# A change to a kernel

A Trainium2 kernel in raw Bass. Each change is traced through the code before it is run; then its result is given, and at the end why.

## The inputs

From the reference program:

~~~python
kernel_name = 'mk_macaron_d2_jaxref_r8_58c84e'
~~~

The reference program's inputs, by name, type and shape:

~~~text
L0_attn_x: float32 [32, 256, 128]
L0_attn_W_qkv: float32 [384, 128]
L0_attn_b_qkv: float32 [384]
L0_ffn_router_w: float32 [128, 8]
L0_ffn_w1: float32 [8, 128, 512]
L0_ffn_b1: float32 [8, 512]
L0_ffn_w2: float32 [8, 512, 128]
L0_ffn_b2: float32 [8, 128]
L0_ffn_gamma: float32 [8, 128]
L0_ffn_beta: float32 [8, 128]
L1_attn_w_q: float32 [128, 1024]
L1_attn_w_k: float32 [128, 1024]
L1_attn_w_v: float32 [128, 1024]
L1_attn_w_o: float32 [1024, 128]
L1_attn_rel_bias_table: float32 [32, 16]
L1_ffn_w_gate: float32 [352, 128]
L1_ffn_w_up: float32 [352, 128]
L1_ffn_w_down: float32 [128, 352]
~~~

## The kernel

This version passes the check below. Parts that the changes do not touch are left out, as marked.

~~~python
from contextlib import ExitStack
import math
import numpy as np
import concourse.bass as bass
import concourse.mybir as mybir
F32 = mybir.dt.float32
F16 = mybir.dt.float16
I32 = mybir.dt.int32
U32 = mybir.dt.uint32
ALU = mybir.AluOpType
ACT = mybir.ActivationFunctionType
AX = mybir.AxisListType
P = 128
D = 128
SEQ = 256
# ... lines 16 to 19 left out
GROUPS = TILES // GT
GN = GT * P
SEQ_TILES = SEQ // P
GROUP_SEQS = GN // SEQ
# ... lines 24 to 42 left out
    def sb(self, name, shape, dtype=F32):
        return self.stack.enter_context(self.nc.sbuf_tensor(self.prefix + name, shape, dtype))
    def ps(self, name, shape, dtype=F32):
        return self.stack.enter_context(self.nc.psum_tensor(self.prefix + name, shape, dtype))
    def sem(self, name):
        self.sems.append(self.stack.enter_context(self.nc.semaphore(self.prefix + name)))
        return self.sems[-1]
class Chain:
    def __init__(self, eng, sem):
        self.eng, self.sem, self.n = eng, sem, 0
# ... lines 53 to 72 left out
        self.rows, self.eps = rows, eps
# ... lines 74 to 80 left out
        for part in range(first_part, self.PARTS):
# ... lines 82 to 123 left out
        zT = m.sb("zT", [P, GN])
        qT = m.sb("qT", [P, GN])
        kT = m.sb("kT", [P, GN])
        val = m.sb("val", [P, GT, D])
# ... lines 128 to 137 left out
        o_ps = m.ps("o_ps", [P, GT, D])
# ... lines 139 to 143 left out
        q_done, k_done, v_done = m.sem("q_done"), m.sem("k_done"), m.sem("v_done")
# ... lines 145 to 284 left out
TOP_K = 2
# ... lines 286 to 291 left out
STEP = 8
STEPS = TILES // STEP
SET = 2
SET_TILES = SET * BLOCK_TILES
SETS = -(-(TOKENS * TOP_K // BLOCK_ROWS + EXPERTS - 1) // (2 * SET)) * 2
# ... lines 297 to 301 left out
RING = 4
# ... lines 303 to 323 left out
def route_tokens(nc, name, x_res, ident, a, w, dram_rows, scattered, stream):
    with ExitStack() as stack:
# ... lines 326 to 332 left out
        before = m.sb("before", [P, P], F16)
        ones = m.sb("ones", [P, P], F16)
# ... lines 335 to 338 left out
        zT = m.sb("zT", [P, STEP * P])
# ... lines 340 to 351 left out
        target = [m.sb(f"target{b}", [P, STEP, TOP_K], U32) for b in range(2)]
# ... lines 353 to 378 left out
        def step_pairs(eng, pair, behind_first=None):
# ... lines 380 to 415 left out
        def _(v):
# ... lines 417 to 454 left out
            def pair(j):
# ... lines 456 to 505 left out
        def _(act):
            def normalise(j, s):
# ... lines 508 to 511 left out
                for r in range(STEP):
                    ins = act.activation(z[s][:, r:r + 1, 0, 0:D], x_res[:, bass.ds(i * STEP + r, 1), :], ACT.Identity,
                                         bias=shift[:, r:r + 1], scale=ln.rstd[:, r:r + 1])
# ... lines 515 to 521 left out
            def pair(j):
# ... lines 523 to 537 left out
        def _(pe):
# ... lines 539 to 559 left out
            def pair(j):
# ... lines 561 to 569 left out
        def _(pool):
            def pair(j):
# ... lines 572 to 584 left out
def run_experts(nc, name, ident, w, dram_rows, dram_results, returned):
    with ExitStack() as stack:
        m = Memory(nc, stack, name)
        z = [m.sb(f"z{b}", [P, SET_TILES, ROW]) for b in range(RING)]
        slot = [m.sb(f"slot{b}", [P, SET_TILES], U32) for b in range(RING)]
# ... lines 590 to 597 left out
        result = [m.sb(f"result{b}", [P, SET_TILES, D]) for b in range(2)]
# ... lines 599 to 601 left out
        o_ps = [m.ps(f"o_ps{b}", [P, SET_TILES, D]) for b in range(2)]
# ... lines 603 to 621 left out
        def early(n, first):
            return isinstance(n, int) and n < first
# ... lines 624 to 674 left out
        def _(pe):
# ... lines 676 to 709 left out
            pair = experts(mybir.EngineType.PE, 1, 2)
# ... lines 711 to 713 left out
            for n in range(SETS):
                following, pair = pair[:SET], pair[SET:]
                for b in range(SET):
# ... lines 717 to 721 left out
                    if b == 0 and not pair and n + 2 < SETS:
                        pair = experts(mybir.EngineType.PE, n + 2, min(2, SETS - n - 2))
                now = following
        @block.scalar
        def _(act):
# ... lines 727 to 731 left out
            def hidden(n, b, e):
                for half in range(HALVES):
                    act.wait_ge(h_done, (n * SET + b) * HALVES + (half + 1))
                    for c in range(half * 2, half * 2 + 2):
                        ins = act.activation(hT[:, b, c, :], h_ps[half][:, c % 2, :], ACT.Gelu, scale=1.0 / (EXPERT_Z_SCALE * W1_SCALE),
                                             bias=w["b1"][:, bass.ds(e, 1), c])
                    ins.then_inc(h_ready, 1)
            def pair(j):
# ... lines 740 to 863 left out
class Combine:
    HALVES = 2
    HALF = GT // HALVES
# ... lines 867 to 875 left out
    def load(self, sp, i, first):
        for h in range(self.HALVES):
# ... lines 878 to 883 left out
            rows = self.HALF * TOP_K
# ... lines 885 to 892 left out
    def weigh_second(self, act, i, first=0):
# ... lines 894 to 900 left out
    def add_first(self, v, i, first=0):
# ... lines 902 to 909 left out
    def add_second(self, eng, i, first=0):
# ... lines 911 to 916 left out
    def add(self, v, i, first=0):
# ... lines 918 to 937 left out
        self.scale = mem.sb(name + "_scale", [P, self.blocks])
        self.inverse = mem.sb(name + "_inverse", [P, self.blocks])
# ... lines 940 to 970 left out
class Fp4Stream:
    def __init__(self, mem, name, width, peak):
        self.width, self.blocks, self.peak = width, width // FP4_BLOCK, peak
        self.raised = mem.sb(name + "_raised", [P, self.blocks])
        self.scale = mem.sb(name + "_scale", [P, self.blocks])
        self.inverse = mem.sb(name + "_inverse", [P, self.blocks])
# ... lines 977 to 983 left out
        return v.tensor_reduce(self.peak, self.blocked(src), AX.X, ALU.max, apply_absolute_value=True)
# ... lines 985 to 990 left out
    def invert(self, v):
        return v.reciprocal(self.inverse[:], self.raised[:])
    def divide(self, eng, src, part=0, parts=1):
        at, size, blocks = self.width // parts * part, self.width // parts, self.blocks // parts
        inverse = self.inverse[:, part * blocks:(part + 1) * blocks]
        return eng.tensor_tensor(self.blocked(self.ratio[:, at:at + size]), self.blocked(src[:, at:at + size]),
                                 self.per_block(inverse, blocks), ALU.mult)
    def size(self, act, sized, part=0, parts=1):
        at, size = self.width // parts * part, self.width // parts
        return act.activation(sized, self.ratio[:, at:at + size], ACT.Abs, scale=STEP_SCALE)
    def round_up(self, v, sized, part=0, parts=1):
        at, size = self.width // parts * part, self.width // parts
        return v.scalar_tensor_tensor(self.steps[:, at:at + size], sized, ROUND, self.ratio[:, at:at + size], ALU.max, ALU.add)
    def round_back(self, v, sized, part=0, parts=1):
        at, size = self.width // parts * part, self.width // parts
        steps = self.steps[:, at:at + size]
        return v.scalar_tensor_tensor(steps, sized, ROUND, steps, ALU.max, ALU.subtract, reverse1=True)
    def rescale(self, eng, out):
        return eng.tensor_tensor(self.blocked(out), self.blocked(self.steps[:]), self.per_block(self.scale[:], self.blocks), ALU.mult)
class Fp4Weights:
# ... lines 1011 to 1013 left out
        self.w_up_gate, self.w_down, self.ident, self.a = w_up_gate, w_down, ident, a
        self.rows = m.sb("rows", [P, self.HALVES + INNER])
# ... lines 1016 to 1019 left out
    def load(self, sp):
        sp.wait_ge(self.zeroed, 1)
        for n, w in enumerate((self.a["w_gate"], self.a["w_up"])):
            for c, (at, rows_here) in enumerate(INNER_CHUNKS):
                col = (n * CHUNK_COUNT + c) * P
                sp.dma_start(self.rows[0:rows_here, col:col + P], w[at:at + rows_here, :]).then_inc(self.loaded, 16)
        sp.dma_start(self.rows[:, self.HALVES:self.HALVES + INNER], self.a["w_down"]).then_inc(self.loaded, 16)
    def zero(self, v):
        v.memset(self.rows[:], 0.0).then_inc(self.zeroed, 1)
    def quantise(self, v, chain):
# ... lines 1030 to 1033 left out
        self.quant.rescale(v, self.rows[:]).then_inc(self.quantised, 1)
# ... lines 1035 to 1045 left out
    def keep(self, act):
        act.wait_ge(self.turned, 3)
        for n in range(2):
            act.activation(self.w_up_gate[:, n * INNER:(n + 1) * INNER], self.t_ps[n][:, 0:INNER], ACT.Copy).then_inc(self.kept, 1)
        for c, (_, size) in enumerate(INNER_CHUNKS):
            act.activation(self.w_down[0:size, c, :], self.t_ps[2][0:size, c * P:(c + 1) * P], ACT.Copy).then_inc(self.kept, 1)
        act.wait_ge(self.kept, 2 + CHUNK_COUNT)
RAW_BESIDE_END = (8, 12, 28)
def fp4_ffn(nc, name, x_res, ident, w_up_gate, w_down, ln, raw_there, out_dram, attention):
    with ExitStack() as stack:
# ... lines 1056 to 1069 left out
        o_ps = m.ps("o_ps", [P, GT, D])
# ... lines 1071 to 1099 left out
        def _(v):
            chain = Chain(v, link)
            def z_scales(i):
# ... lines 1103 to 1108 left out
                quant_z.invert(v).then_inc(z_inverted, 1)
# ... lines 1110 to 1121 left out
            def h_scales(i):
# ... lines 1123 to 1125 left out
                quant_h.invert(v).then_inc(h_inverted, 1)
# ... lines 1127 to 1137 left out
            def add_output(i):
                v.wait_ge(o_done, i + 1)
                xg = x_res[:, bass.ds(i * GT, GT), :]
                v.scalar_tensor_tensor(xg, o_ps[:], 0.5, xg, ALU.mult, ALU.add).then_inc(o_free, 1)
# ... lines 1142 to 1215 left out
        def _(act):
            def normalise(i):
                if there(i, -1):
                    act.wait_ge(z_divided, i)
                for r in range(GT):
                    t = bass.ds(i * GT + r, 1)
                    ins = act.activation(z[:, r * D:(r + 1) * D], x_res[:, t, :].rearrange("p t d -> p (t d)"), ACT.Identity,
                                         bias=shift[:, t], scale=ln.rstd[:, t])
# ... lines 1224 to 1237 left out
            def z_turn(i):
# ... lines 1239 to 1241 left out
                act.activation(zqT[:], t_ps[:], ACT.Copy).then_inc(zqT_ready, 1)
# ... lines 1243 to 1247 left out
            def h_turn(i, r):
                act.wait_ge(h_turned, i * GT + (r + 1))
                act.activation(hqT[r % 2][:], t_ps[:, 0:CHUNK_COUNT * P].rearrange("p (c t) -> p c t", t=P),
                               ACT.Copy).then_inc(hqT_ready, 1)
# ... lines 1252 to 1285 left out
            last = GROUPS - 1
# ... lines 1287 to 1295 left out
        def _(pe):
# ... lines 1297 to 1341 left out
            def body(i):
                ahead, behind = there(i, 1), there(i, -1)
# ... lines 1344 to 1368 left out
            last = GROUPS - 1
# ... lines 1370 to 1374 left out
HEADS = 16
D_HEAD = 64
# ... lines 1377 to 1379 left out
QUAD = 4
QUADS = HEADS // QUAD
PROBS = 4
SCORES = 2
TURNS = 4
NEGS = 2
OUTPUTS = 2
# ... lines 1387 to 1399 stand in the diff
GROUP_PAIRS = GROUP_SEQS * HEADS // 2
DISTANCES = 2 * SEQ
class PositionBias:
    def __init__(self, nc, m, bias, a):
        self.bias, self.a = bias, a
        self.vec_dram = nc.dram_tensor("bias_by_distance", (HEADS, DISTANCES), F32, kind="Internal").ap()
# ... lines 1406 to 1418 left out
    def skew(self, sp):
        sp.wait_ge(self.written, 16)
        for t in range(SEQ_TILES):
            src = bass.AP(self.vec_dram.tensor, t * P, [[1, P], [DISTANCES, HEADS], [1, SEQ]])
            sp.dma_start(self.reversed[:, t, :, :], src).then_inc(self.skewed, 16)
# ... lines 1424 to 1426 left out
    def keep(self, act):
        act.wait_ge(self.picked, 1)
        act.activation(self.vec[:], self.vec_ps[0:HEADS, :], ACT.Copy).then_inc(self.kept, 1)
    def turn_round(self, act):
        act.wait_ge(self.skewed, 16 * SEQ_TILES)
        for t in range(SEQ_TILES):
            act.activation(self.bias[:, t, :, :], self.reversed[:, t, :, ::-1], ACT.Copy, scale=SCORE_SCALE).then_inc(self.bias_ready, 1)
        act.wait_ge(self.bias_ready, SEQ_TILES)
# ... lines 1435 to 1497 left out
class AttentionWeights:
# ... lines 1499 to 1502 left out
        self.wo = m.sb("wo", [P, HEADS // 2, D])
        self.loaded = m.sem("attention_loaded")
    def load(self, sp):
        sp.dma_start(self.w[:, Q], self.a["wq"]).then_inc(self.loaded, 16)
        sp.dma_start(self.w[:, K], self.a["wk"]).then_inc(self.loaded, 16)
        sp.dma_start(self.w[:, V], self.a["wv"]).then_inc(self.loaded, 16)
        sp.dma_start(self.wo[:], self.a["wo"]).then_inc(self.loaded, 16)
    def wait(self, eng):
        eng.wait_ge(self.loaded, self.LOADS)
def bias_attention(nc, name, x_res, ident, bias, norms, weights, raw_done):
    with ExitStack() as stack:
        m = Memory(nc, stack, name)
# ... lines 1515 to 1526 stand in the diff
        neg = [m.sb(f"neg{b}", [P, 2, SEQ_TILES, SEQ]) for b in range(NEGS)]
        neg_max = [m.sb(f"neg_max{b}", [P, 2, SEQ_TILES]) for b in range(NEGS)]
        raised = [m.sb(f"raised{b}", [P, 2, SEQ_TILES]) for b in range(NEGS)]
        prob = [m.sb(f"prob{b}", [P, 2, SEQ_TILES, SEQ]) for b in range(PROBS)]
# ... lines 1531 to 1537 stand in the diff
        s_ps = [m.ps(f"s_ps{b}", [P, SEQ_TILES, SEQ]) for b in range(2 * SCORES)]
        o_ps = [m.ps(f"o_ps{b}", [P, 2, SEQ]) for b in range(OUTPUTS)]
# ... lines 1540 to 1552 stand in the diff
        r_done, r_added = ([m.sem(f"r_{key}{b}") for b in range(GROUP_SEQS)] for key in ("done", "added"))
        carried, max_begun, taken = m.sem("carried"), m.sem("max_begun"), m.sem("taken")
        value_ready, ones_ready = m.sem("value_ready"), m.sem("ones_ready")
        block = stack.enter_context(nc.Block())
# ... lines 1557 to 1563 stand in the diff
        def early(i, p, n):
            return isinstance(i, int) and i * GROUP_PAIRS + p < n
        def pair_behind(i, p, n):
            return (i, p + n) if p + n < GROUP_PAIRS else (i + 1, p + n - GROUP_PAIRS)
        def pair_before(i, p, n):
            if p >= n:
                return (i, p - n)
            return None if first_group(i) else (i - 1, p - n + GROUP_PAIRS)
        def nth(i, p):
            return i * GROUP_PAIRS + (p + 1)
        def owner(p):
            return HIGH_BY[p % len(HIGH_BY)]
        def nth_high(i, p):
            rounds, per_round = GROUP_PAIRS // len(HIGH_BY), HIGH_BY.count(owner(p))
            return i * (rounds * per_round) + (p // len(HIGH_BY) * per_round + HIGH_BY[:p % len(HIGH_BY) + 1].count(owner(p)))
        def turn_use(i, p):
            return i * (GROUP_PAIRS // TURNS) + (p // TURNS + 1)
        def qk_use(i, g, n):
            return i * (HEADS // 2) + (g * QUAD_PAIRS + n + 1)
        def v_use(i, g):
            return i * QUADS + (g + 1)
        def place(p):
            return p // QUAD, p % QUAD // QUAD_PAIRS, p % QUAD_PAIRS
# ... lines 1587 to 1596 stand in the diff
            def turn_high(i, p):
                sp.wait_ge(p_high[owner(p)], nth_high(i, p))
                sp.sem_inc(carried, 1)
                if not early(i, p, TURNS):
                    sp.wait_ge(o_done, nth(i, p) - TURNS)
                    sp.sem_inc(carried, 1)
                turn(p, HIGH)
            def turn_low(i, p):
                sp.wait_ge(p_low, nth(i, p))
                sp.sem_inc(carried, 1)
                turn(p, LOW)
            def turn(p, part):
                sp.dma_start_transpose(probT[p % TURNS][:, part].rearrange("p h t c q -> p (h t c) q"),
                                       parts[p % PROBS][:, part].rearrange("p h t n -> p (h t n)")).then_inc(turned[p % TURNS], 16)
            def copy_for_values(i):
# ... lines 1612 to 1618 stand in the diff
                for p in range(GROUP_PAIRS):
                    turn_high(i, p)
                    turn_low(i, p)
                    if p == Z_PAIR and ahead:
                        copy_for_values(i + 1)
# ... lines 1624 to 1628 left out
        def _(v):
            chain = Chain(v, link)
            def biased_max(i, p):
                g, b, n = place(p)
                v.wait_ge(s_done, nth(i, p))
                if not early(i, p, NEGS):
                    v.wait_ge(exp_ready, nth(i, p) - NEGS)
                v.sem_inc(max_begun, 1)
                for h in range(2):
                    for t in range(SEQ_TILES):
                        ins = v.tensor_tensor_reduce(neg[p % NEGS][:, h, t, :], s_ps[p % SCORES * 2 + h][:, t, :], bias[:, t, g * QUAD + n * 2 + h, :],
                                                     -1.0 / SCORE_SCALE, HUGE, ALU.add, ALU.min, neg_max[p % NEGS][:, h, t:t + 1])
                ins.then_inc(max_done, 1)
            def raise_max(i, p):
                v.wait_ge(max_done, nth(i, p))
# ... lines 1644 to 1658 stand in the diff
            def normalise_output(i, p):
                g, b, n = place(p)
                v.wait_ge(wide_kept, nth(i, p))
                if (g, b, n) == (0, 1, 0) and not first_group(i):
                    v.wait_ge(r_done[1], i)
                v.sem_inc(max_begun, 1)
                v.tensor_tensor(outT[b][:, g * QUAD_PAIRS + n, :], o_ps[p % OUTPUTS][:, 0, :], inverse_wide[p % OUTPUTS][:], ALU.mult)\
# ... lines 1666 to 1687 stand in the diff
                v.wait_ge(r_added[1], i + 1)
                v.sem_inc(max_begun, 1)
# ... lines 1690 to 1726 stand in the diff
            norms.raw(v, raw_done, TILES - raw_done, x_res)
            chain.link(v.memset(norms.tmp[:], 0.0))
            norms.statistics(v, chain, None, first_part=1)
            v.scalar_tensor_tensor(shift[:], norms.mv[:, :, 0], -1.0, norms.rstd[:], ALU.mult, ALU.mult).then_inc(stats_ready, 1)
            for of in (Q, K, V):
                v.wait_ge(w_split_high, of + 1)
# ... lines 1733 to 1758 stand in the diff
            def normalise(i):
                for r in range(GT):
# ... lines 1761 to 1776 stand in the diff
                    act.wait_ge(turned[p % TURNS], 32 * (turn_use(i, p) - 1))
# ... lines 1778 to 1812 stand in the diff
            act.wait_ge(stats_ready, 1)
# ... lines 1814 to 1821 stand in the diff
        @block.gpsimd
        def _(pool):
            def high_part(i, p):
                pool.wait_ge(exp_ready, nth(i, p))
                if not early(i, p, PROBS):
# ... lines 1827 to 1833 stand in the diff
                                   parts[p % PROBS][:, HIGH].rearrange("p h t n -> p (h t n)"), ALU.subtract).then_inc(p_low, 1)
            def group(i):
                for p in range(GROUP_PAIRS):
                    if owner(p) == BY_POOL:
                        high_part(i, p)
                    low_part(i, p)
            pool.wait_ge(ones_ready, 1)
            group(0)
            loop_groups(pool, 1, GROUPS, group)
        @block.tensor
        def _(pe):
# ... lines 1845 to 1887 stand in the diff
                    pe.wait_ge(qk_low[of], qk_use(i, g, n))
                if not early(i, p, SCORES):
                    pe.wait_ge(max_done, nth(i, p) - SCORES)
                toks = slice(b * SEQ, (b + 1) * SEQ)
                for t in range(SEQ_TILES):
                    rows = slice(b * SEQ + t * P, b * SEQ + (t + 1) * P)
                    for c, (q_part, k_part) in enumerate(PASSES):
# ... lines 1895 to 1899 left out
            def outputs(i, p):
                g, b, n = place(p)
                pe.wait_ge(v_low[b], v_use(i, g))
                if not early(i, p, OUTPUTS):
                    pe.wait_ge(o_kept, nth(i, p) - OUTPUTS)
                pe.wait_ge(turned[p % TURNS], 32 * turn_use(i, p))
                for c in range(SEQ_TILES):
                    for a, (v_part, p_part) in enumerate(PASSES):
                        for h in range(2):
                            cols = slice((n * 2 + h) * D_HEAD, (n * 2 + h + 1) * D_HEAD)
                            half = slice(h * D_HEAD, (h + 1) * D_HEAD)
                            pe.matmul(o_ps[p % OUTPUTS][half, 0, :].rearrange("p (t q) -> p t q", q=P), val[g % 2][:, v_part, b * SEQ_TILES + c, cols],
                                      probT[p % TURNS][:, p_part, h, :, c, :], start=c == 0 and a == 0,
                                      stop=c + 1 == SEQ_TILES and a + 1 == len(PASSES))
# ... lines 1914 to 1968 stand in the diff
            last = GROUPS - 1
# ... lines 1970 to 1977 stand in the diff
    def __init__(self, m, x_res, ident, x_dram, ident_dram):
        self.x_res, self.ident, self.x_dram, self.ident_dram = x_res, ident, x_dram, ident_dram
        self.ident_in = m.sem("ident_in")
        self.x_in = [m.sem(f"x_in{n}") for n in range(STREAM_PARTS)]
# ... lines 1982 to 1984 left out
    def load_ident(self, eng):
        eng.dma_start(self.ident[:], self.ident_dram).then_inc(self.ident_in, 16)
# ... lines 1987 to 1990 left out
def build(nc, a, out):
    x_dram = a["x"].rearrange("(t p) d -> p t d", p=P)
    out_dram = out.rearrange("(t p) d -> p t d", p=P)
    with ExitStack() as stack:
        m = Memory(nc, stack, "top_", clears=False)
        x_res = m.sb("x_res", [P, TILES, D])
        ident = m.sb("ident", [P, P])
# ... lines 1998 to 2000 left out
        bias = m.sb("bias", [P, SEQ_TILES, HEADS, SEQ])
# ... lines 2002 to 2029 left out
    half, exact = BUCKETS // 2, BUCKETS // 4
# ... lines 2031 to 2078 left out
~~~

## The check

Each version is built for the chip and then run in the instruction-level simulator with its race detector on. The run must end, and the outputs must be finite and agree with the reference within bounds. A version can fail by a data race, a semaphore race, a deadlock, NaN or inf, wrong values, a read of memory that it has not written, or a refusal by the build. The simulator fills memory that was never written with NaN and refuses most reads of bytes that still belong to an earlier tile.

## Change 1, to the kernel above

~~~diff
--- before.py
+++ after.py
@@ -1387,13 +1387,12 @@
 OUTPUT_LAG = 4
 Z_PAIR, RESULT_PAIRS = 10, (2, 6)
 OWNERS = BY_ACT, BY_POOL = range(2)
-HIGH_BY = (BY_ACT, BY_POOL)
+HIGH_BY = (BY_ACT, BY_POOL, BY_POOL, BY_POOL)
 Z_SCALE = 2.0 ** 8
 A_SCALE = 2.0 ** 4
 QK_SCALE = 2.0 ** 5
 VALUE_SCALE = 2.0 ** 4
 PROB_SCALE = 2.0 ** 11
-INVERSE_SCALE = 2.0 ** 19
 SCORE_SCALE = QK_SCALE * QK_SCALE
 QUAD_PAIRS = QUAD // 2
 Q, K, V = range(3)
@@ -1515,12 +1514,11 @@
         w, wo = weights.w, weights.wo
         w_high = m.sb("w_high", [P, 3, HEADS // 2, D], F16)
         w_low = m.sb("w_low", [P, 3, HEADS // 2, D], F16)
-        ident_half = m.sb("ident_half", [P, P], F16)
         z = m.sb("z", [P, GT, D])
         shift = m.sb("shift", [P, TILES])
         zT = m.sb("zT", [P, 2, GN], F16)
         valueT = m.sb("valueT", [P, 2, GN], F16)
-        ones = m.sb("ones", [P, 2, SEQ_TILES])
+        ones = m.sb("ones", [P, 1])
         raises = m.sb("raises", [P, 2, SEQ_TILES])
         qkT = [m.sb(f"qkT{b}", [P, 2, 2, QUAD_PAIRS, GN], F16) for b in range(2)]
         val = [m.sb(f"val{b}", [P, 2, GT, QUAD * D_HEAD], F16) for b in range(2)]
@@ -1531,7 +1529,6 @@
         total = [m.sb(f"total{b}", [P, 2, SEQ_TILES]) for b in range(PROBS)]
         inverse = [m.sb(f"inverse{b}", [P, 2, SEQ_TILES]) for b in range(PROBS)]
         inverse_wide = [m.sb(f"inverse_wide{b}", [P, SEQ]) for b in range(OUTPUTS)]
-        inverse_parts = [m.sb(f"inverse_parts{b}", [P, 2, SEQ_TILES, 2], F16) for b in range(PROBS)]
         parts = [m.sb(f"parts{b}", [P, 2, 2, SEQ_TILES, SEQ], F16) for b in range(PROBS)]
         probT = [m.sb(f"probT{b}", [P, 2, 2, SEQ_TILES, SEQ_TILES, P], F16) for b in range(TURNS)]
         outT = [m.sb(f"outT{b}", [P, HEADS // 2, SEQ]) for b in range(GROUP_SEQS)]
@@ -1540,13 +1537,13 @@
         first_ps = m.ps("first_ps", [P, 512])
         second_ps = m.ps("second_ps", [P, 512])
         link = m.sem("link")
-        w_split_high, w_split_low, ident_ready = m.sem("w_split_high"), m.sem("w_split_low"), m.sem("ident_ready")
+        w_split_high, w_split_low = m.sem("w_split_high"), m.sem("w_split_low")
         stats_ready, z_ready = m.sem("stats_ready"), m.sem("z_ready")
         z_done, z_high, z_low = m.sem("z_done"), m.sem("z_high"), m.sem("z_low")
         qk_done, qk_high, qk_low = ([m.sem(f"{of}_{key}") for of in ("q", "k")] for key in ("done", "high", "low"))
         v_done, v_high, v_low = ([m.sem(f"v{b}_{key}") for b in range(GROUP_SEQS)] for key in ("done", "high", "low"))
         s_done, max_done, max_ready, exp_ready = m.sem("s_done"), m.sem("max_done"), m.sem("max_ready"), m.sem("exp_ready")
-        inverted, inverse_high, inverse_ready = m.sem("inverted"), m.sem("inverse_high"), m.sem("inverse_ready")
+        inverse_ready = m.sem("inverse_ready")
         p_high, p_low = [m.sem(f"p_high{n}") for n in OWNERS], m.sem("p_low")
         turned = [m.sem(f"turned{b}") for b in range(TURNS)]
         o_done, wide_kept, o_kept = m.sem("o_done"), m.sem("wide_kept"), m.sem("o_kept")
@@ -1557,7 +1554,7 @@
         HIGH, LOW = range(2)
         PASSES = ((HIGH, HIGH), (HIGH, LOW), (LOW, HIGH))
         QK_RESCALE, V_RESCALE = QK_SCALE / (Z_SCALE * A_SCALE), VALUE_SCALE / (Z_SCALE * A_SCALE)
-        RESULT_RESCALE = 1.0 / (VALUE_SCALE * INVERSE_SCALE)
+        RESULT_RESCALE = 1.0 / VALUE_SCALE
         RAISE = math.log(PROB_SCALE)
         def first_group(i):
             return isinstance(i, int) and i == 0
@@ -1587,10 +1584,10 @@
         def follows(i, g):
             return (i, g + 1) if g + 1 < QUADS else (i + 1, 0)
         def projects(p, ahead):
-            return p % QUAD != QUAD_PAIRS and (p // QUAD + 1 < QUADS or ahead)
-        def slot_before(i, p, first, ahead):
+            return p // QUAD + 1 < QUADS or ahead
+        def step_before(i, p, first):
             if p > 0:
-                return (i, p - 1) if projects(p - 1, ahead) else None
+                return (i, p - 1)
             return None if first else (i - 1, GROUP_PAIRS - 1)
         @block.sync
         def _(sp):
@@ -1612,7 +1609,7 @@
                 sp.wait_ge(z_low, i + 1)
                 sp.sem_inc(carried, 1)
                 if not first_group(i):
-                    sp.wait_ge(v_done[0], v_use(i - 1, QUADS - 1))
+                    sp.wait_ge(v_done[1], v_use(i - 1, QUADS - 1))
                     sp.sem_inc(carried, 1)
                 sp.dma_start(valueT[:], zT[:]).then_inc(value_ready, 16)
             def group(i, ahead):
@@ -1644,15 +1641,7 @@
                 v.scalar_tensor_tensor(raised[p % NEGS][:], neg_max[p % NEGS][:], 1.0, raises[:], ALU.mult, ALU.add).then_inc(max_ready, 1)
             def invert(i, p):
                 v.wait_ge(exp_ready, nth(i, p))
-                v.reciprocal(inverse[p % PROBS][:], total[p % PROBS][:]).then_inc(inverted, 1)
-            def keep_inverse_high(i, p):
-                v.wait_ge(inverted, nth(i, p))
-                v.scalar_tensor_tensor(inverse_parts[p % PROBS][:, HIGH], inverse[p % PROBS][:].rearrange("p h t -> p t h"), INVERSE_SCALE,
-                                       ones[:], ALU.mult, ALU.mult).then_inc(inverse_high, 1)
-            def keep_inverse_low(i, p):
-                v.wait_ge(inverse_high, nth(i, p))
-                v.scalar_tensor_tensor(inverse_parts[p % PROBS][:, LOW], inverse[p % PROBS][:].rearrange("p h t -> p t h"), INVERSE_SCALE,
-                                       inverse_parts[p % PROBS][:, HIGH], ALU.mult, ALU.subtract).then_inc(inverse_ready, 1)
+                v.reciprocal(inverse[p % PROBS][:], total[p % PROBS][:]).then_inc(inverse_ready, 1)
             def keep_wide(i, p):
                 v.wait_ge(o_done, nth(i, p))
                 v.tensor_scalar(inverse_wide[p % OUTPUTS][:], o_ps[p % OUTPUTS][:, 1, :], 1.0, None, ALU.mult).then_inc(wide_kept, 1)
@@ -1666,22 +1655,31 @@
                     .then_inc(o_kept, 1)
             def keep_low_z(i):
                 v.wait_ge(z_high, i + 1)
-                v.scalar_tensor_tensor(zT[:, LOW, :], first_ps[:], Z_SCALE, zT[:, HIGH, :], ALU.mult, ALU.subtract).then_inc(z_low, 1)
-            def keep_low_qk(i, g, n):
-                for of, bank in ((Q, first_ps), (K, second_ps)):
-                    v.wait_ge(qk_high[of], qk_use(i, g, n))
-                    v.scalar_tensor_tensor(qkT[g % 2][:, LOW, of, n, :], bank[:], QK_RESCALE, qkT[g % 2][:, HIGH, of, n, :], ALU.mult, ALU.subtract)\
-                        .then_inc(qk_low[of], 1)
-            def keep_low_v(i, g):
-                for b, bank in ((1, second_ps), (0, first_ps)):
-                    v.wait_ge(v_high[b], v_use(i, g))
-                    rows = slice(b * SEQ_TILES, (b + 1) * SEQ_TILES)
-                    v.scalar_tensor_tensor(val[g % 2][:, LOW, rows, :].rearrange("p r c -> p (r c)"), bank[:], V_RESCALE,
-                                           val[g % 2][:, HIGH, rows, :].rearrange("p r c -> p (r c)"), ALU.mult, ALU.subtract).then_inc(v_low[b], 1)
-            def add_result(i, b):
+                v.scalar_tensor_tensor(zT[:, LOW, :], second_ps[:], Z_SCALE, zT[:, HIGH, :], ALU.mult, ALU.subtract).then_inc(z_low, 1)
+            def keep_low_qk(i, g, n, of):
+                v.wait_ge(qk_high[of], qk_use(i, g, n))
+                v.scalar_tensor_tensor(qkT[g % 2][:, LOW, of, n, :], (first_ps, second_ps)[of][:], QK_RESCALE, qkT[g % 2][:, HIGH, of, n, :],
+                                       ALU.mult, ALU.subtract).then_inc(qk_low[of], 1)
+            def keep_low_v(i, g, b):
+                v.wait_ge(v_high[b], v_use(i, g))
+                rows = slice(b * SEQ_TILES, (b + 1) * SEQ_TILES)
+                v.scalar_tensor_tensor(val[g % 2][:, LOW, rows, :].rearrange("p r c -> p (r c)"), (first_ps, second_ps)[b][:], V_RESCALE,
+                                       val[g % 2][:, HIGH, rows, :].rearrange("p r c -> p (r c)"), ALU.mult, ALU.subtract).then_inc(v_low[b], 1)
+            def keep_low_front(i, p):
+                target, j = follows(i, p // QUAD), p % QUAD
+                if j < 2:
+                    keep_low_qk(*target, j, Q)
+                elif j == 3:
+                    keep_low_v(*target, 0)
+            def keep_low_back(i, p):
+                target, j = follows(i, p // QUAD), p % QUAD
+                if j < 2:
+                    keep_low_qk(*target, j, K)
+                elif j == 3:
+                    keep_low_v(*target, 1)
+            def add_result(i, b, bank):
                 v.wait_ge(r_done[b], i + 1)
                 xs = x_res[:, bass.ds(i * GT + b * SEQ_TILES, SEQ_TILES), :]
-                bank = (first_ps, second_ps)[b]
                 v.scalar_tensor_tensor(xs, bank[:, 0:SEQ_TILES * D].rearrange("p (t d) -> p t d", d=D), RESULT_RESCALE, xs, ALU.mult, ALU.add)\
                     .then_inc(r_added[b], 1)
             def statistics_behind(i):
@@ -1690,37 +1688,31 @@
                 norms.raw(v, i * GT, GT, x_res)
             def body(i, first, ahead):
                 for p in range(GROUP_PAIRS):
-                    g, j = p // QUAD, p % QUAD
-                    before = {n: pair_before(i, p, n) for n in (1, 2, 5)}
-                    if before[5]:
-                        keep_wide(*before[5])
-                    if before[2]:
-                        keep_inverse_high(*before[2])
-                    if before[5]:
-                        normalise_output(*before[5])
-                    if p + 1 < GROUP_PAIRS or ahead:
+                    ahead_one = p + 1 < GROUP_PAIRS or ahead
+                    behind_one, behind_five = pair_before(i, p, 1), pair_before(i, p, 5)
+                    step = step_before(i, p, first)
+                    if p == RESULT_PAIRS[0] + 1 and not first:
+                        add_result(i - 1, 0, second_ps)
+                    if p == RESULT_PAIRS[1] + 1 and not first:
+                        add_result(i - 1, 1, second_ps)
+                    if p == Z_PAIR + 1 and ahead:
+                        keep_low_z(i + 1)
+                    if step and (p == 0 or projects(p - 1, ahead)):
+                        keep_low_back(*step)
+                    if behind_five:
+                        keep_wide(*behind_five)
+                    if ahead_one:
                         biased_max(*pair_behind(i, p, 1))
-                    if before[2]:
-                        keep_inverse_low(*before[2])
-                    if p + 1 < GROUP_PAIRS or ahead:
+                    if behind_five:
+                        normalise_output(*behind_five)
+                    if ahead_one:
                         raise_max(*pair_behind(i, p, 1))
-                    if p == RESULT_PAIRS[0] + 1 and not first:
-                        add_result(i - 1, 0)
-                    if p == RESULT_PAIRS[1] + 1 and not first:
-                        add_result(i - 1, 1)
+                    if projects(p, ahead):
+                        keep_low_front(i, p)
+                    if behind_one:
+                        invert(*behind_one)
                     if p == RESULT_PAIRS[1] + 2 and not first:
                         statistics_behind(i - 1)
-                    if p == Z_PAIR + 1 and ahead:
-                        keep_low_z(i + 1)
-                    slot = slot_before(i, p, first, ahead)
-                    if slot:
-                        target, j = follows(slot[0], slot[1] // QUAD), slot[1] % QUAD
-                        if j < QUAD_PAIRS:
-                            keep_low_qk(*target, j)
-                        else:
-                            keep_low_v(*target)
-                    if before[1]:
-                        invert(*before[1])
             chain.restart()
             v.memset(raises[:], RAISE)
             v.memset(ones[:], 1.0).then_inc(ones_ready, 1)
@@ -1733,26 +1725,22 @@
                 v.scalar_tensor_tensor(w_low[:, of], w[:, of], A_SCALE, w_high[:, of], ALU.mult, ALU.subtract).then_inc(w_split_low, 1)
             keep_low_z(0)
             for n in range(QUAD_PAIRS):
-                keep_low_qk(0, 0, n)
+                for of in (Q, K):
+                    keep_low_qk(0, 0, n, of)
             biased_max(0, 0)
-            keep_low_v(0, 0)
+            for b in range(GROUP_SEQS):
+                keep_low_v(0, 0, b)
             raise_max(0, 0)
             body(0, True, True)
             loop_groups(v, 1, GROUPS - 1, lambda i: body(i, False, True))
             body(GROUPS - 1, False, False)
             last = GROUPS - 1
-            keep_wide(last, GROUP_PAIRS - 5)
-            normalise_output(last, GROUP_PAIRS - 5)
-            keep_inverse_high(last, GROUP_PAIRS - 2)
             invert(last, GROUP_PAIRS - 1)
-            keep_inverse_low(last, GROUP_PAIRS - 2)
-            keep_inverse_high(last, GROUP_PAIRS - 1)
-            keep_inverse_low(last, GROUP_PAIRS - 1)
-            for p in range(GROUP_PAIRS - 4, GROUP_PAIRS):
+            for p in range(GROUP_PAIRS - 5, GROUP_PAIRS):
                 keep_wide(last, p)
                 normalise_output(last, p)
-            for b in range(GROUP_SEQS):
-                add_result(last, b)
+            for b, bank in enumerate((first_ps, second_ps)):
+                add_result(last, b, bank)
             statistics_behind(last)
         @block.scalar
         def _(act):
@@ -1761,16 +1749,17 @@
                     t = bass.ds(i * GT + r, 1)
                     ins = act.activation(z[:, r:r + 1, :], x_res[:, t, :], ACT.Identity, bias=shift[:, t], scale=norms.rstd[:, t])
                 ins.then_inc(z_ready, 1)
-            def exponent(i, p):
-                act.wait_ge(max_ready, nth(i, p))
-                if not early(i, p, PROBS):
-                    act.wait_ge(p_low, nth(i, p) - PROBS)
-                    act.wait_ge(inverse_ready, nth(i, p) - PROBS)
-                for h in range(2):
-                    for t in range(SEQ_TILES):
-                        ins = act.activation(prob[p % PROBS][:, h, t, :], neg[p % NEGS][:, h, t, :], ACT.Exp, bias=raised[p % NEGS][:, h, t:t + 1],
-                                             scale=-1.0, accum_out=total[p % PROBS][:, h, t:t + 1])
-                ins.then_inc(exp_ready, 1)
+            def exponent(i, p, h):
+                if h == 0:
+                    act.wait_ge(max_ready, nth(i, p))
+                    if not early(i, p, PROBS):
+                        act.wait_ge(p_low, nth(i, p) - PROBS)
+                        act.wait_ge(inverse_ready, nth(i, p) - PROBS)
+                for t in range(SEQ_TILES):
+                    ins = act.activation(prob[p % PROBS][:, h, t, :], neg[p % NEGS][:, h, t, :], ACT.Exp, bias=raised[p % NEGS][:, h, t:t + 1],
+                                         scale=-1.0, accum_out=total[p % PROBS][:, h, t:t + 1])
+                if h == 1:
+                    ins.then_inc(exp_ready, 1)
             def high_part(i, p):
                 act.wait_ge(exp_ready, nth(i, p))
                 if not early(i, p, PROBS):
@@ -1778,35 +1767,43 @@
                 act.activation(parts[p % PROBS][:, HIGH], prob[p % PROBS][:], ACT.Copy).then_inc(p_high[BY_ACT], 1)
             def take_high_z(i):
                 act.wait_ge(z_done, i + 1)
-                act.activation(zT[:, HIGH, :], first_ps[:], ACT.Copy, scale=Z_SCALE).then_inc(z_high, 1)
-            def take_high_qk(i, g, n):
-                for of, bank in ((Q, first_ps), (K, second_ps)):
-                    act.wait_ge(qk_done[of], qk_use(i, g, n))
-                    act.activation(qkT[g % 2][:, HIGH, of, n, :], bank[:], ACT.Copy, scale=QK_RESCALE).then_inc(qk_high[of], 1)
-            def take_high_v(i, g):
-                for b, bank in ((1, second_ps), (0, first_ps)):
-                    act.wait_ge(v_done[b], v_use(i, g))
-                    rows = slice(b * SEQ_TILES, (b + 1) * SEQ_TILES)
-                    act.activation(val[g % 2][:, HIGH, rows, :].rearrange("p r c -> p (r c)"), bank[:], ACT.Copy, scale=V_RESCALE)\
-                        .then_inc(v_high[b], 1)
+                act.activation(zT[:, HIGH, :], second_ps[:], ACT.Copy, scale=Z_SCALE).then_inc(z_high, 1)
+            def take_high_qk(i, g, n, of):
+                act.wait_ge(qk_done[of], qk_use(i, g, n))
+                act.activation(qkT[g % 2][:, HIGH, of, n, :], (first_ps, second_ps)[of][:], ACT.Copy, scale=QK_RESCALE).then_inc(qk_high[of], 1)
+            def take_high_v(i, g, b):
+                act.wait_ge(v_done[b], v_use(i, g))
+                rows = slice(b * SEQ_TILES, (b + 1) * SEQ_TILES)
+                act.activation(val[g % 2][:, HIGH, rows, :].rearrange("p r c -> p (r c)"), (first_ps, second_ps)[b][:], ACT.Copy, scale=V_RESCALE)\
+                    .then_inc(v_high[b], 1)
+            def take_high_front(i, p):
+                target, j = follows(i, p // QUAD), p % QUAD
+                if j < 2:
+                    take_high_qk(*target, j, Q)
+                elif j == 3:
+                    take_high_v(*target, 0)
+            def take_high_back(i, p):
+                target, j = follows(i, p // QUAD), p % QUAD
+                if j < 2:
+                    take_high_qk(*target, j, K)
+                elif j == 3:
+                    take_high_v(*target, 1)
             def body(i, first, ahead):
                 for p in range(GROUP_PAIRS):
+                    step = step_before(i, p, first)
                     if p == Z_PAIR + 1 and ahead:
                         take_high_z(i + 1)
-                    slot = slot_before(i, p, first, ahead)
-                    if slot:
-                        target, j = follows(slot[0], slot[1] // QUAD), slot[1] % QUAD
-                        if j < QUAD_PAIRS:
-                            take_high_qk(*target, j)
-                        else:
-                            take_high_v(*target)
-                    exponent(i, p)
+                    if step and (p == 0 or projects(p - 1, ahead)):
+                        take_high_back(*step)
+                    exponent(i, p, 0)
+                    if projects(p, ahead):
+                        take_high_front(i, p)
+                    exponent(i, p, 1)
                     if p == Z_PAIR - 3 and ahead:
                         normalise(i + 1)
                     if owner(p) == BY_ACT:
                         high_part(i, p)
             act.preload_act_table_set("exp_and_others")
-            act.activation(ident_half[:], ident[:], ACT.Copy).then_inc(ident_ready, 1)
             weights.wait(act)
             for of in (Q, K, V):
                 act.activation(w_high[:, of], w[:, of], ACT.Copy, scale=A_SCALE).then_inc(w_split_high, 1)
@@ -1814,8 +1811,10 @@
             normalise(0)
             take_high_z(0)
             for n in range(QUAD_PAIRS):
-                take_high_qk(0, 0, n)
-            take_high_v(0, 0)
+                for of in (Q, K):
+                    take_high_qk(0, 0, n, of)
+            for b in range(GROUP_SEQS):
+                take_high_v(0, 0, b)
             body(0, True, True)
             loop_groups(act, 1, GROUPS - 1, lambda i: body(i, False, True))
             body(GROUPS - 1, False, False)
@@ -1827,7 +1826,7 @@
                     pool.wait_ge(turned[p % TURNS], 32 * (turn_use(i, p) - 1))
                 pool.sem_inc(taken, 1)
                 pool.tensor_scalar(parts[p % PROBS][:, HIGH].rearrange("p h t n -> p (h t n)"), prob[p % PROBS][:].rearrange("p h t n -> p (h t n)"),
-                                   ones[:, 0, 0:1], 1.0, ALU.mult, ALU.mult).then_inc(p_high[BY_POOL], 1)
+                                   ones[:], 1.0, ALU.mult, ALU.mult).then_inc(p_high[BY_POOL], 1)
             def low_part(i, p):
                 pool.wait_ge(p_high[owner(p)], nth_high(i, p))
                 pool.tensor_tensor(parts[p % PROBS][:, LOW].rearrange("p h t n -> p (h t n)"), prob[p % PROBS][:].rearrange("p h t n -> p (h t n)"),
@@ -1845,43 +1844,51 @@
             def turn_z(i):
                 pe.wait_ge(z_ready, i + 1)
                 if not first_group(i):
-                    pe.wait_ge(qk_low[Q], qk_use(i - 1, QUADS - 1, QUAD_PAIRS - 1))
+                    pe.wait_ge(qk_low[K], qk_use(i - 1, QUADS - 1, QUAD_PAIRS - 1))
                 for r in range(GT):
-                    ins = pe.transpose(first_ps[:, r * P:(r + 1) * P], z[:, r, :], ident[:])
+                    ins = pe.transpose(second_ps[:, r * P:(r + 1) * P], z[:, r, :], ident[:])
                 ins.then_inc(z_done, 1)
             def three_passes(out, lhsT, rhs):
                 for n, (left, right) in enumerate(PASSES):
                     ins = pe.matmul(out, lhsT[left], rhs[right], start=n == 0, stop=n + 1 == len(PASSES))
                 return ins
-            def project_qk(i, g, n):
+            def project_qk(i, g, n, of):
                 if n > 0:
-                    pe.wait_ge(qk_low[Q], qk_use(i, g, n) - 1)
-                    pe.wait_ge(qk_low[K], qk_use(i, g, n) - 1)
+                    pe.wait_ge(qk_low[of], qk_use(i, g, n) - 1)
                 elif g > 0 or not first_group(i):
-                    for b in range(GROUP_SEQS):
-                        pe.wait_ge(v_low[b], v_use(i, g) - 1)
+                    pe.wait_ge(v_low[of], v_use(i, g) - 1)
                 if (g, n) == (0, 0):
                     pe.wait_ge(z_low, i + 1)
-                for of, bank in ((Q, first_ps), (K, second_ps)):
-                    pair = g * QUAD_PAIRS + n
-                    three_passes(bank[:], [part[:, of, pair, :] for part in (w_high, w_low)], [zT[:, part, :] for part in (HIGH, LOW)])\
-                        .then_inc(qk_done[of], 1)
-            def project_v(i, g, src, z_behind):
-                for of in (Q, K):
-                    pe.wait_ge(qk_low[of], qk_use(i, g, QUAD_PAIRS - 1))
-                if not first_group(i):
-                    if g == 1:
-                        pe.wait_ge(r_added[0], i)
-                    if g == 2:
-                        pe.wait_ge(r_added[1], i)
-                if z_behind:
-                    pe.wait_ge(z_low, i + 2)
-                for b, bank in ((1, second_ps), (0, first_ps)):
-                    for t in range(SEQ_TILES):
-                        toks = slice((b * SEQ_TILES + t) * P, (b * SEQ_TILES + t + 1) * P)
-                        ins = three_passes(bank[:, t * QUAD * D_HEAD:(t + 1) * QUAD * D_HEAD], [src[:, part, toks] for part in (HIGH, LOW)],
-                                           [part[:, V, g * QUAD_PAIRS:(g + 1) * QUAD_PAIRS, :].rearrange("p n c -> p (n c)") for part in (w_high, w_low)])
-                    ins.then_inc(v_done[b], 1)
+                pair = g * QUAD_PAIRS + n
+                three_passes((first_ps, second_ps)[of][:], [part[:, of, pair, :] for part in (w_high, w_low)], [zT[:, part, :] for part in (HIGH, LOW)])\
+                    .then_inc(qk_done[of], 1)
+            def project_v(i, g, b, src):
+                pe.wait_ge(qk_low[b], qk_use(i, g, QUAD_PAIRS - 1))
+                if b == 1 and g in (1, 2) and not first_group(i):
+                    pe.wait_ge(r_added[g - 1], i)
+                for t in range(SEQ_TILES):
+                    toks = slice((b * SEQ_TILES + t) * P, (b * SEQ_TILES + t + 1) * P)
+                    ins = three_passes((first_ps, second_ps)[b][:, t * QUAD * D_HEAD:(t + 1) * QUAD * D_HEAD], [src[:, part, toks] for part in (HIGH, LOW)],
+                                       [part[:, V, g * QUAD_PAIRS:(g + 1) * QUAD_PAIRS, :].rearrange("p n c -> p (n c)") for part in (w_high, w_low)])
+                ins.then_inc(v_done[b], 1)
+            def project_front(i, p):
+                target, j = follows(i, p // QUAD), p % QUAD
+                if j < 2:
+                    project_qk(*target, j, Q)
+                elif j == 3:
+                    if p == QUAD - 1:
+                        pe.wait_ge(value_ready, i * 16 + 16)
+                    if p == GROUP_PAIRS - 1:
+                        pe.wait_ge(value_ready, i * 16 + 32)
+                    project_v(*target, 0, valueT)
+            def project_back(i, p, ahead):
+                target, j = follows(i, p // QUAD), p % QUAD
+                if j < 2:
+                    project_qk(*target, j, K)
+                elif j == 3:
+                    if p == Z_PAIR + 1 and ahead:
+                        pe.wait_ge(z_low, i + 2)
+                    project_v(*target, 1, valueT)
             def scores(i, p):
                 g, b, n = place(p)
                 for of in (Q, K):
@@ -1914,55 +1921,47 @@
             def spread_inverse(i, p):
                 pe.wait_ge(inverse_ready, nth(i, p))
                 for t in range(SEQ_TILES):
-                    for part in (HIGH, LOW):
-                        for h in range(2):
-                            half = slice(h * D_HEAD, (h + 1) * D_HEAD)
-                            each = inverse_parts[p % PROBS][:, part, t, h:h + 1].to_broadcast([P, D_HEAD])
-                            ins = pe.matmul(o_ps[p % OUTPUTS][half, 1, t * P:(t + 1) * P], each, ident_half[:], start=part == HIGH, stop=part == LOW)
+                    for h in range(2):
+                        half = slice(h * D_HEAD, (h + 1) * D_HEAD)
+                        each = inverse[p % PROBS][:, h, t:t + 1].to_broadcast([P, D_HEAD])
+                        ins = pe.matmul(o_ps[p % OUTPUTS][half, 1, t * P:(t + 1) * P], each, ident[:], start=True, stop=True)
                 ins.then_inc(o_done, 1)
-            def result(i, b, bank_free, uses):
-                pe.wait_ge(bank_free, uses)
+            def result(i, b, bank):
                 pe.wait_ge(o_kept, i * GROUP_PAIRS + (GROUP_PAIRS - QUAD_PAIRS * (GROUP_SEQS - 1 - b)))
                 for t in range(SEQ_TILES):
                     for n in range(HEADS // 2):
-                        ins = pe.matmul((first_ps, second_ps)[b][:, t * D:(t + 1) * D], outT[b][:, n, t * P:(t + 1) * P], wo[:, n, :],
+                        ins = pe.matmul(bank[:, t * D:(t + 1) * D], outT[b][:, n, t * P:(t + 1) * P], wo[:, n, :],
                                         start=n == 0, stop=n + 1 == HEADS // 2)
                 ins.then_inc(r_done[b], 1)
             def body(i, first, ahead):
                 for p in range(GROUP_PAIRS):
-                    g, j = p // QUAD, p % QUAD
+                    if projects(p, ahead):
+                        project_front(i, p)
                     if p + 2 < GROUP_PAIRS or ahead:
                         scores(*pair_behind(i, p, 2))
                     before = pair_before(i, p, OUTPUT_LAG)
                     if before:
                         outputs(*before)
                         spread_inverse(*before)
-                    if p == RESULT_PAIRS[0] and not first:
-                        result(i - 1, 0, qk_low[Q], qk_use(i, 1, QUAD_PAIRS - 1))
-                    if p == RESULT_PAIRS[1] and not first:
-                        result(i - 1, 1, qk_low[K], qk_use(i, 2, QUAD_PAIRS - 1))
+                    if p in RESULT_PAIRS and not first:
+                        b = RESULT_PAIRS.index(p)
+                        pe.wait_ge(qk_low[K], qk_use(i, b + 1, QUAD_PAIRS - 1))
+                        result(i - 1, b, second_ps)
                     if p == Z_PAIR and ahead:
                         turn_z(i + 1)
                     if projects(p, ahead):
-                        target = follows(i, g)
-                        if j < QUAD_PAIRS:
-                            project_qk(*target, j)
-                        else:
-                            if p == QUAD - 1:
-                                pe.wait_ge(value_ready, i * 16 + 16)
-                            if p == GROUP_PAIRS - 1:
-                                pe.wait_ge(value_ready, i * 16 + 32)
-                            project_v(*target, valueT, p == Z_PAIR + 1 and ahead)
+                        project_back(i, p, ahead)
             weights.wait(pe)
             turn_z(0)
             pe.wait_ge(w_split_low, 2)
             for n in range(QUAD_PAIRS):
-                project_qk(0, 0, n)
+                for of in (Q, K):
+                    project_qk(0, 0, n, of)
             for p in range(SCORES):
                 scores(0, p)
             pe.wait_ge(w_split_low, 3)
-            project_v(0, 0, zT, False)
-            pe.wait_ge(ident_ready, 1)
+            for b in range(GROUP_SEQS):
+                project_v(0, 0, b, zT)
             body(0, True, True)
             loop_groups(pe, 1, GROUPS - 1, lambda i: body(i, False, True))
             body(GROUPS - 1, False, False)
@@ -1970,8 +1969,9 @@
             for p in range(GROUP_PAIRS - OUTPUT_LAG, GROUP_PAIRS):
                 outputs(last, p)
                 spread_inverse(last, p)
-            for b in range(GROUP_SEQS):
-                result(last, b, v_low[b], v_use(last, QUADS - 1))
+            for b, bank in enumerate((first_ps, second_ps)):
+                pe.wait_ge(v_low[b], v_use(last, QUADS - 1))
+                result(last, b, bank)
 PHASES = ("M0", "A0", "M1", "C1", "F0", "A1", "F1")
 STREAM_PARTS = 4
 class Stream:
~~~

### Trace

**Step 1. The hunks in order.**
- Constants: `HIGH_BY` grows to four entries; `INVERSE_SCALE` goes.
- Buffers: `ident_half` and `inverse_parts` go; `ones` becomes `[P, 1]`.
- Semaphores: `ident_ready`, `inverted`, `inverse_high` go.
- `RESULT_RESCALE` becomes `1.0 / VALUE_SCALE`; `projects` and `step_before` replace the slot rule.
- Sync: `valueT` is guarded by `v_done[1]`.
- Vector: `invert` now raises `inverse_ready`; z moves to `second_ps`; low parts are split into front and back; body and tail are reordered.
- Scalar: `exponent` is split by h; the high parts are split.
- Pool: the scalar operand is `ones[:]`.
- Tensor: projections split per bank, `spread_inverse` reads `inverse` in fp32, results use `second_ps`.

**Step 2. Owner counts.** GROUP_PAIRS = 16 and `HIGH_BY` has 4 entries, so there are 4 rounds. Scalar owns p = 0, 4, 8, 12 (4 per group), Pool the other 12. `nth_high(i, 5)` = 12i + 1·3 + 1 = 12i + 4, and Pool's increments are for p = 1, 2, 3, 5, so the fourth is right. For p = 15 it gives 12i + 12. Closed.

**Step 3. Scaling.** `prob` and `total` both carry 2^11, so 1/total cancels it. What remains is VALUE_SCALE, removed by `RESULT_RESCALE = 1.0 / VALUE_SCALE`.

**Step 4. New matmul operands.** `inverse[...][:, h, t:t + 1].to_broadcast([P, D_HEAD])` and `ident[:]` are both fp32 in SBUF. The output is 64 partitions by 128 columns, inside the one 2048-byte bank of `o_ps`. `start=True` clears flags, not data, as the Trainium skill's PSUM page says, and `outputs` has finished accumulating in that bank earlier in the PE order. `ident` was already read by `turn_z`. Nothing here needs `ident_ready`. Pool's `ones[:]` is a written `[P, 1]` scalar, ordered by `ones_ready`.

**Step 5. Bank second_ps, middle group i.** PE p=1 back projects K for g=1, n=1. At p=2 `pe.wait_ge(qk_low[K], ...)` precedes `result(i-1, 0, second_ps)`. At p=3 `project_v(i, 1, 1)` waits `r_added[0] >= i`, raised by vector at its p=3. The same pattern holds at p=6 and 7 with `r_added[1]`. At p=10 `turn_z(i+1)` waits for K of g=3, and at p=11 the back V projection waits `z_low, i + 2`. The next K, n=0, waits `v_low[1]`. The bank is handed over cleanly.

**Step 6. Bank first_ps.** Q n=0 waits `v_low[0]`, Q n=1 waits `qk_low[Q]`, V b=0 waits `qk_low[0]`. The tail result waits `v_low[0]` at `v_use(last, 3)`. Nothing else writes it inside the body.

**Step 7. Do front and back cycles deadlock?** At step p, PE back needs vector's `keep_low_back` at the head of step p, which needs PE back of p-1. Vector's `biased_max(p+1)` needs PE scores from step p-1. PE `scores(p+2)` needs `max_done(p)`, from vector step p-1. Scalar's front needs PE front p, and comes after `exponent(p, 0)`, fed by `raise_max(p)` at vector p-1. At p=2, `result(i-1, 0)` needs pair 13's `o_kept`, from vector p=2, which asks for `o_done` from PE p=1. No cycle. Sync at p=10 waits `v_done[1]` of PE p=11, whose outputs are pair 7, already transposed. No cycle either.

**Step 8. val and qkT reuse.** V for quad g+1, b=0, overwrites rows read by pairs 4g-4 and 4g-3, issued on PE before front 4g+3. Rows b=1 are read by pair 4g-1 in the same PE step, before back raises `v_done[1]`. The Trainium skill's tensor page has MATMULs complete in program order, so this closes. `qkT` for quad g-1 is last read by scores at step 4g-3, before front 4g. `valueT` is last read by b=1 in g=3, matching `v_done[1]`.

**Step 9. Split exponent.** The waits occur at h=0 and `exp_ready` rises after h=1 on the same FIFO queue. `total` and `prob` reuse stays under `inverse_ready` and `p_low` of pair p-4. Fine.

**Step 10. The inverse buffer has a new reader.** PE now reads `inverse[p % PROBS]` directly. Who keeps `invert(p)` from overwriting what `spread_inverse(p-4)` reads? In body step p the vector queue runs `keep_wide(*behind_five)`, which waits `o_done` for pair p-5, then `invert(*behind_one)`, which writes pair p-1's slot. Pair p-1 and p-5 share a slot, so the wait covers it. At p=0 of a middle group, pair 11 is waited for before `invert` of 15. Step 15 of the last group waits for pair 10, then inverts 14; slot 2, covered.

**Step 11. The tail.** After the last body comes `invert(last, GROUP_PAIRS - 1)`, writing `inverse[3]`. Only afterwards does `for p in range(GROUP_PAIRS - 5, GROUP_PAIRS)` run `keep_wide(last, 11)`, which holds the wait on `o_done` for pair 11. The removed tail ran `keep_wide(last, GROUP_PAIRS - 5)` first. PE's `spread_inverse(last, 11)` reads `inverse[3]` in its step 15.

**Step 12. Does another path order them?** `invert(15)` waits only `exp_ready` for 15. Scalar's exponent 15 waits `max_ready` 15, `p_low` 11 and `inverse_ready` 11. `p_low` 11 leads to Pool's high part, which waits for the transpose of pair 7. `max_ready` 15 leads to `s_done` 15, PE step 13. The highest `o_done` seen by vector is pair 10. With `ahead` false, `projects(12..15)` is false, so no projection wait ties scalar or vector to PE step 15. Sync's `o_done` wait for pair 11 stands before `turn_high` of 15, which is not upstream of exponent 15. The read and write are unordered: PE may read 15's reciprocals for pair 11.

**Step 13. Weighing.** Banks, counts, scales and queue progress hold on the printed lines. The single fault is the vector write of `inverse[3]` in the tail against PE's read for pair 11. The missing order exists on every schedule, though wrong numbers appear only on some, so the race detector should be what meets it. The forecast is a data race in SBUF.

Verdict before the run: it fails with a data race (chance of passing: 8 in 100).

### Result

The version failed with a data race.

~~~text
RaceCondition: Single-core race (core 0)
WRITE(p5_inverse3) without proper synchronization with prior op READ(p5_inverse3) which is PE instruction #14215, but this WRITE is only synchronized with PE instructions through #14202.
Prior Instruction I-27239 :  PE Matmult wait:S[p5_inverse_ready]>=252 out=[dt.float32@p5_o_ps1_set+256:[[512, 64], [1, 128]]] in=[dt.float32@top_ident_set:[[128, 128], [1, 128]], dt.float32@p5_inverse3_set:[[4, 128], [0, 64]]] start_tensor_calc=True stop_tensor_calc=True tile_size=(128, 64) tile_position=(0, 0) 
Current Instruction I-24114 : DVE Reciprocal wait:S[p5_exp_ready]>=256 out=[dt.float32@p5_inverse3_set:[[4, 128], [1, 4]]] in=[dt.float32@p5_total3_set:[[4, 128], [1, 4]]]  update:S[p5_inverse_ready]++1
~~~

## Trying a fix

Steps 11 and 12 found this fault: the read waiting `p5_inverse_ready` >= 252 is pair 11 of group 15, PE #14215; the DVE `Reciprocal` waiting `p5_exp_ready` >= 256 inverts pair 15, ordered only through PE #14202. The repair must put pair 11's `o_done` wait before that inversion.

~~~diff
--- before.py
+++ after.py
@@ -1736,6 +1736,8 @@
             body(GROUPS - 1, False, False)
             last = GROUPS - 1
+            keep_wide(last, GROUP_PAIRS - 5)
+            normalise_output(last, GROUP_PAIRS - 5)
             invert(last, GROUP_PAIRS - 1)
-            for p in range(GROUP_PAIRS - 5, GROUP_PAIRS):
+            for p in range(GROUP_PAIRS - 4, GROUP_PAIRS):
                 keep_wide(last, p)
                 normalise_output(last, p)
~~~

The `o_done` wait of pair 11 now stands before the write of `inverse[3]`, as it does across the group seam in `body`. PE reaches pair 11 without pair 15's inverse: `outputs` and `spread_inverse` for it need only pairs already handled by vector, so no cycle forms. Each pair is still kept and normalised once, in order. The remaining risk is a second race that stopped runs never reached, in the final results or in a later phase. Chance of passing: 88 in 100.

The patched version passed the check.

The run confirms that waiting for pair 11's `o_done` before inverting pair 15 cures the race; the patched version was not run on a chip. `normalise_output` for pair 11 was moved ahead of the inversion too, though `keep_wide` alone supplies the wait, so the patch is slightly wider than the fault needs and restores the old tail's order. It takes back no other part of the change.

## Why change 1 failed

The rule comes from the reuse of the four slots: a write to `inverse[p % PROBS]` must follow PE's read for pair p-4 in that slot. In the passing kernel PE read `inverse_parts`, only the vector queue read `inverse`, and the old tail ran `keep_wide(last, GROUP_PAIRS - 5)` first.

A chip is exposed too: the Trainium skill's overview says engines run independently unless a semaphore orders them, so PE could spread pair 15's reciprocals for pair 11. Not run on a chip.

The trace in hindsight. Steps 10 to 12 decided it: the body's cover by `keep_wide`, the tail that lost it, and the search for another ordering path.

One false phrase, in step 1: "results use `second_ps`". That holds in `body`; the tail's `enumerate((first_ps, second_ps))` gives b=0 `first_ps`, as step 6 already has it.

The patched version's pass supports steps 5 to 9 on banks, progress and buffer reuse in the simulator. The trace named no second fault, and none showed.

To carry over. When a change removes an intermediate copy so that another engine reads the source buffer directly, check every overwrite of that buffer, in the body and again in the tail, for an order after that reader's completion, by a direct wait or through a chain of other waits.
